# Earlier layer-norm and key preparation for later groups, and the top-two expert weights moved from the vector engine to the scalar engine

A Trainium2 kernel in raw Bass, reviewed for correctness before it was run.

## The reference

~~~python
import numpy as np
import jax
import jax.numpy as jnp
def _softmax(x, axis=-1):
    return jax.nn.softmax(x, axis=axis)
def _gelu(x):
    return jax.nn.gelu(x, approximate=True)
def _silu(x):
    return jax.nn.silu(x)
def _sigmoid(x):
    return jax.nn.sigmoid(x)
def _layernorm(x, axis=-1, eps=1e-05):
    m = jnp.mean(x, axis=axis, keepdims=True)
    v = jnp.var(x, axis=axis, keepdims=True)
    return (x - m) / jnp.sqrt(v + eps)
def _scatter_add(tgt, idx, src, axis=0):
    return tgt.at[idx].add(src)
def _segment_sum(src, seg, n):
    return jax.ops.segment_sum(src, seg, n)
kernel_name = 'mk_xattn_ffn_d1_seqx_r8_473591'
def setup_inputs(seed: int=0):
    np.random.seed(seed)
    _w = jnp.asarray
    def _rec_inputs():
        import jax
        import jax.numpy as jnp
        _rk = jax.random.key(seed)
        x = -0.0002928 + 1 * jax.random.normal(jax.random.fold_in(_rk, 1), (32, 64, 128), jnp.float32)
        _lenS = 64 - jax.random.randint(jax.random.fold_in(_rk, 7), (32,), 0, max(1, 64 // 4) + 1, jnp.int32)
        _lenS2 = 64 - jax.random.randint(jax.random.fold_in(_rk, 8), (32,), 0, max(1, 64 // 4) + 1, jnp.int32)
        _ctx_1024P = jax.random.normal(jax.random.fold_in(_rk, 11), (32, 16, 128), jnp.float32)
        _ctx_1024c = jax.random.dirichlet(jax.random.fold_in(_rk, 511), 0.3 * jnp.ones((16,), jnp.float32), (32, 64))
        _ctx_1024t = jnp.einsum('bsk,bkd->bsd', _ctx_1024c, _ctx_1024P)
        _ctx_1024t = _ctx_1024t * jax.lax.rsqrt(jnp.mean(jnp.square(_ctx_1024t)) + 1e-12) * 0.953939
        ctx_1024 = -1.39393e-06 + 0.999914 * (_ctx_1024t + 0.3 * jax.random.normal(jax.random.fold_in(_rk, 611), (32, 64, 128), jnp.float32))
        _validS = jnp.arange(64)[None, :] < _lenS[:, None]
        _validS2 = jnp.arange(64)[None, :] < _lenS2[:, None]
        _causal = jnp.tril(jnp.ones((64, 64), dtype=bool))
        mask_Bx1x1xS2_bk0 = jnp.logical_not(jnp.broadcast_to(_validS2[:, None, None, :], (32, 1, 1, 64)))
        return (x, ctx_1024, mask_Bx1x1xS2_bk0)
    x, ctx_1024, mask_Bx1x1xS2_bk0 = _rec_inputs()
    def _L0_xattn_setup():
        import jax, jax.numpy as jnp
        import numpy as np
        N_HEAD = 16
        NEG_INF = -1000000000.0
        key = jax.random.key(seed)
        ks = jax.random.split(key, 8)
        B, S, D = (2, 256, 128)
        q = jax.random.normal(ks[0], (B, S, D), dtype=jnp.float32)
        k = jax.random.normal(ks[1], (B, S, D), dtype=jnp.float32)
        v = jax.random.normal(ks[2], (B, S, D), dtype=jnp.float32)
        mask = jax.random.randint(ks[3], (B, 1, 1, S), 0, 2).astype(bool)
        init = (1.0 / np.sqrt(D)).astype(np.float32) if isinstance(np.sqrt(D), np.ndarray) else np.float32(1.0 / np.sqrt(D))
        Wq = jax.random.normal(ks[4], (D, D), dtype=jnp.float32) * init
        Wk = jax.random.normal(ks[5], (D, D), dtype=jnp.float32) * init
        Wv = jax.random.normal(ks[6], (D, D), dtype=jnp.float32) * init
        Wo = jax.random.normal(ks[7], (D, D), dtype=jnp.float32) * init
        return {'q': q, 'k': k, 'v': v, 'mask': mask, 'Wq': Wq, 'Wk': Wk, 'Wv': Wv, 'Wo': Wo}
    _L0_xattn_all = _L0_xattn_setup()
    _L0_xattn_in = {k: v for k, v in _L0_xattn_all.items() if k in ('Wq', 'Wk', 'Wv', 'Wo')}
    del _L0_xattn_all
    def _L0_ffn_setup():
        import jax, jax.numpy as jnp
        import numpy as np
        DIM = 128
        EXPERT_DIM = 64
        N_EXPERTS = 16
        TOPK = 2
        SHARED_HIDDEN = EXPERT_DIM * TOPK
        B, T = (4, 128)
        def _moe_forward(x, router_w, router_bias, up_proj, gate_proj, down_proj, sh_gate, sh_up, sh_down):
            Bb, Tt, D = x.shape
            flat = x.reshape(Bb * Tt, D)
            N = flat.shape[0]
            logits = flat @ router_w.T
            topk_scores, topk_idx = jax.lax.top_k(logits + router_bias, TOPK)
            topk_scores = jax.nn.softmax(topk_scores, axis=-1)
            combine = jnp.zeros((N, N_EXPERTS), flat.dtype)
            combine = combine.at[jnp.arange(N)[:, None], topk_idx].add(topk_scores)
            up_all = jnp.einsum('nd,kde->nke', flat, up_proj)
            gate_all = jnp.einsum('nd,kde->nke', flat, gate_proj)
            hidden = jax.nn.silu(gate_all) * up_all
            down_all = jnp.einsum('nke,ked->nkd', hidden, down_proj)
            out = jnp.einsum('nk,nkd->nd', combine, down_all)
            sh_hidden = jax.nn.silu(flat @ sh_gate.T) * (flat @ sh_up.T)
            out = out + sh_hidden @ sh_down.T
            return out.reshape(Bb, Tt, D)
        key = jax.random.key(seed)
        ks = jax.random.split(key, 9)
        std = 0.02
        return {'x': jax.random.normal(ks[0], (B, T, DIM), jnp.float32), 'router_w': jax.random.normal(ks[1], (N_EXPERTS, DIM), jnp.float32) * std, 'router_bias': jnp.zeros((N_EXPERTS,), jnp.float32), 'up_proj': jax.random.normal(ks[2], (N_EXPERTS, DIM, EXPERT_DIM), jnp.float32) * std, 'gate_proj': jax.random.normal(ks[3], (N_EXPERTS, DIM, EXPERT_DIM), jnp.float32) * std, 'down_proj': jax.random.normal(ks[4], (N_EXPERTS, EXPERT_DIM, DIM), jnp.float32) * std, 'sh_gate': jax.random.normal(ks[5], (SHARED_HIDDEN, DIM), jnp.float32) * std, 'sh_up': jax.random.normal(ks[6], (SHARED_HIDDEN, DIM), jnp.float32) * std, 'sh_down': jax.random.normal(ks[7], (DIM, SHARED_HIDDEN), jnp.float32) * std}
    _L0_ffn_all = _L0_ffn_setup()
    _L0_ffn_in = {k: v for k, v in _L0_ffn_all.items() if k in ('router_w', 'router_bias', 'up_proj', 'gate_proj', 'down_proj', 'sh_gate', 'sh_up', 'sh_down')}
    del _L0_ffn_all
    return {'x': x, 'ctx_1024': ctx_1024, 'mask_Bx1x1xS2_bk0': mask_Bx1x1xS2_bk0, 'L0_xattn_Wq': _L0_xattn_in['Wq'], 'L0_xattn_Wk': _L0_xattn_in['Wk'], 'L0_xattn_Wv': _L0_xattn_in['Wv'], 'L0_xattn_Wo': _L0_xattn_in['Wo'], 'L0_ffn_router_w': _L0_ffn_in['router_w'], 'L0_ffn_router_bias': _L0_ffn_in['router_bias'], 'L0_ffn_up_proj': _L0_ffn_in['up_proj'], 'L0_ffn_gate_proj': _L0_ffn_in['gate_proj'], 'L0_ffn_down_proj': _L0_ffn_in['down_proj'], 'L0_ffn_sh_gate': _L0_ffn_in['sh_gate'], 'L0_ffn_sh_up': _L0_ffn_in['sh_up'], 'L0_ffn_sh_down': _L0_ffn_in['sh_down']}
def reference(x, ctx_1024, mask_Bx1x1xS2_bk0, L0_xattn_Wq, L0_xattn_Wk, L0_xattn_Wv, L0_xattn_Wo, L0_ffn_router_w, L0_ffn_router_bias, L0_ffn_up_proj, L0_ffn_gate_proj, L0_ffn_down_proj, L0_ffn_sh_gate, L0_ffn_sh_up, L0_ffn_sh_down):
    import jax
    import jax.numpy as jnp
    def _L0_xattn_ref(q, k, v, mask, Wq, Wk, Wv, Wo):
        import jax, jax.numpy as jnp
        import numpy as np
        N_HEAD = 16
        NEG_INF = -1000000000.0
        B, S, D = q.shape
        dk = D // N_HEAD
        scale = dk ** (-0.5)
        def split_heads(x, W):
            return (x @ W.T).reshape(B, -1, N_HEAD, dk).transpose(0, 2, 1, 3)
        qh = split_heads(q, Wq)
        kh = split_heads(k, Wk)
        vh = split_heads(v, Wv)
        scores = jnp.einsum('bhqd,bhkd->bhqk', qh, kh) / scale
        scores = jnp.where(mask, NEG_INF, scores)
        attn = jax.nn.softmax(scores, axis=-1)
        ctx = jnp.einsum('bhqk,bhkd->bhqd', attn, vh)
        ctx = ctx.transpose(0, 2, 1, 3).reshape(B, S, D)
        return ctx @ Wo.T
    def _L0_ffn_ref(x, router_w, router_bias, up_proj, gate_proj, down_proj, sh_gate, sh_up, sh_down):
        import jax, jax.numpy as jnp
        import numpy as np
        DIM = 128
        EXPERT_DIM = 64
        N_EXPERTS = 16
        TOPK = 2
        SHARED_HIDDEN = EXPERT_DIM * TOPK
        B, T = (4, 128)
        def _moe_forward(x, router_w, router_bias, up_proj, gate_proj, down_proj, sh_gate, sh_up, sh_down):
            Bb, Tt, D = x.shape
            flat = x.reshape(Bb * Tt, D)
            N = flat.shape[0]
            logits = flat @ router_w.T
            topk_scores, topk_idx = jax.lax.top_k(logits + router_bias, TOPK)
            topk_scores = jax.nn.softmax(topk_scores, axis=-1)
            combine = jnp.zeros((N, N_EXPERTS), flat.dtype)
            combine = combine.at[jnp.arange(N)[:, None], topk_idx].add(topk_scores)
            up_all = jnp.einsum('nd,kde->nke', flat, up_proj)
            gate_all = jnp.einsum('nd,kde->nke', flat, gate_proj)
            hidden = jax.nn.silu(gate_all) * up_all
            down_all = jnp.einsum('nke,ked->nkd', hidden, down_proj)
            out = jnp.einsum('nk,nkd->nd', combine, down_all)
            sh_hidden = jax.nn.silu(flat @ sh_gate.T) * (flat @ sh_up.T)
            out = out + sh_hidden @ sh_down.T
            return out.reshape(Bb, Tt, D)
        return _moe_forward(x, router_w, router_bias, up_proj, gate_proj, down_proj, sh_gate, sh_up, sh_down)
    x = x + _L0_xattn_ref(_layernorm(x, axis=-1), ctx_1024, ctx_1024, mask_Bx1x1xS2_bk0, L0_xattn_Wq, L0_xattn_Wk, L0_xattn_Wv, L0_xattn_Wo)
    x = x + _L0_ffn_ref(_layernorm(x, axis=-1), L0_ffn_router_w, L0_ffn_router_bias, L0_ffn_up_proj, L0_ffn_gate_proj, L0_ffn_down_proj, L0_ffn_sh_gate, L0_ffn_sh_up, L0_ffn_sh_down)
    return x
_drawn_inputs = setup_inputs
def setup_inputs(seed=0):
    import zlib
    import numpy as np
    out = dict(_drawn_inputs(seed))
    spreads = {'L0_ffn_router_bias': (0.0, 0.8)}
    factors = {'L0_ffn_router_w': 8.0,
     'L0_ffn_up_proj': 8.0,
     'L0_ffn_gate_proj': 8.0,
     'L0_ffn_down_proj': 8.0,
     'L0_ffn_sh_gate': 8.0,
     'L0_ffn_sh_up': 8.0,
     'L0_ffn_sh_down': 8.0}
    for name, (base, spread) in spreads.items():
        noise = np.random.default_rng([zlib.crc32(name.encode()), seed]).standard_normal(out[name].shape)
        drawn = base * np.exp(spread * noise) if base else spread * noise
        out[name] = jnp.asarray(drawn.astype(out[name].dtype))
    for name, factor in factors.items():
        out[name] = (out[name] * factor).astype(out[name].dtype)
    return out
~~~

## The kernel before

This version passed the check below.

Parts that the change does not touch are left out, as marked.

~~~python
from contextlib import ExitStack
import numpy as np
import concourse.bass as bass
from concourse import mybir
F32 = mybir.dt.float32
F32R = mybir.dt.float32r
BF16 = mybir.dt.bfloat16
U8 = mybir.dt.uint8
U32 = mybir.dt.uint32
ALU = mybir.AluOpType
ACT = mybir.ActivationFunctionType
AX_X = mybir.AxisListType.X
P = 128
BATCHES, S, D = 32, 64, 128
HEADS, DK = 16, 8
TOKENS = BATCHES * S
TILES = TOKENS // P
BPT = P // S
HG = HEADS // 2
ROWS = HG * DK
PAIRS = HEADS // 2
DV = DK + 1
PW = 32
EXPERTS, E_DIM = 16, 64
EPAIRS = EXPERTS // 2
UNITS = EPAIRS + 1
GT = 4
GROUPS = TILES // GT
GN = GT * P
LN_EPS = 1e-5
W_MOE = 3 * UNITS * P
W_UNIT = 3 * P
W_STEP = W_MOE // TILES
W_FIRST = 4 * W_STEP
CB_BUFS = 4
SCORE_SCALE = float(DK) ** 0.5
def build_program(nc, x, x_t, ctx_t, mask_row, mask_half, mask_col, w_att, router_bias, w_moe, consts, out):
    stack = ExitStack()
    with stack:
        def sb(name, shape, dt=F32):
            return stack.enter_context(nc.sbuf_tensor(name, shape, dt))
        def sem(name):
            return stack.enter_context(nc.semaphore(name))
# ... lines 44 to 63 left out
        comb_dram = nc.dram_tensor("comb_rows", (2, EXPERTS, TOKENS // 2), F32, kind="Internal").ap()
# ... lines 65 to 124 left out
        banks = [stack.enter_context(nc.psum_tensor(f"bank{i}", [P, GN], F32)) for i in range(8)]
# ... lines 126 to 236 left out
        LEAD, TRAIL = -1, 3
        STEPS = 4
# ... lines 239 to 270 left out
        def wait_hid(eng, g, m):
# ... lines 272 to 275 left out
            else:
                eng.wait_ge(s_hid, g * EPAIRS + (m + 1))
        def combined(eng, ops, half, written):
            tiles = slice(half * TILES // 2, (half + 1) * TILES // 2)
            eng.wait_ge(s_w_top, half + 1)
            for k, dst in ((0, comb[half]), (1, comb_b[half])):
                last = ops.tensor_tensor(dst[:, :, :], dst[:, :, :],
                                         w_top[:, tiles, k].rearrange("p (o t) -> p o t", o=1)
                                         .broadcast_to([P, EXPERTS, TILES // 2]), ALU.mult)
            last.then_inc(written, 1)
            eng.wait_ge(written, 1)
            ops.tensor_tensor(comb[half][:, :, :], comb[half][:, :, :], comb_b[half][:, :, :], ALU.add).then_inc(written, 1)
        def w_slice(w, u, kind):
            c = (3 * u + kind) * P
# ... lines 290 to 292 left out
        def _(sp):
            sp.dma_start(consts_sb[:, :], consts).then_inc(s_const, 16)
            sp.dma_start(w_att_sb[:, :], w_att).then_inc(s_wproj, 16)
            for g in range(GROUPS):
                cols = slice(g * GN, (g + 1) * GN)
                sp.dma_start(ctxt_sb[:, cols], ctx_t[:, cols]).then_inc(s_ctxt[g], 16)
                if g > 0:
                    tiles = slice((g - 1) * GT, g * GT)
                    sp.dma_start(x_sb[:, tiles, :], x_view[:, tiles, :]).then_inc(s_x[g - 1], 16)
            sp.dma_start(x_sb[:, 3 * GT:, :], x_view[:, 3 * GT:, :]).then_inc(s_x[3], 16)
            sp.dma_start(w_moe_sb[:, 0:W_FIRST], w_moe[:, 0:W_FIRST]).then_inc(s_wmoe[0], 16)
            sp.dma_start(w_moe_sb[:, W_FIRST:], w_moe[:, W_FIRST:]).then_inc(s_wmoe[1], 16)
            def result_out(n):
                sp.wait_ge(s_y, n + 1)
                tiles = slice(n * GT, (n + 1) * GT) if n < GROUPS - 1 else last_half(n - (GROUPS - 1))
                sp.dma_start(out_view[:, tiles, :], x_sb[:, tiles, :]).then_inc(s_out, 16)
            def weights_out(half):
                sp.wait_ge(s_ct_sb, half + 1)
                sp.dma_start(comb_dram[half].rearrange("e (t n) -> (e t) n", n=P), comb_row[half][:, :])\
                    .then_inc(s_comb_out[half], 16)
                sp.wait_ge(s_comb_out[half], 16)
            def weights_of_pair(g, pair):
                n = g * EPAIRS + pair
# ... lines 316 to 329 left out
            for h in range(2):
                result_out(GROUPS - 1 + h)
            sp.wait_ge(s_out, 16 * (GROUPS + 1))
        @block.gpsimd
        def _(pool):
            nc.gpsimd.memset(half_sb[:, :], 0.5).then_inc(s_half, 1)
            nc.gpsimd.memset(neg_half[:, :], -0.5).then_inc(s_half, 1)
            nc.gpsimd.memset(eps_sb[:, :], LN_EPS).then_inc(s_half, 1)
# ... lines 338 to 342 left out
            pool.wait_ge(s_half, 4)
            def rstd1_of(g):
                p = g % 2
                tiles = slice(g * GT, (g + 1) * GT)
                pool.wait_ge(s_veps1, g + 1)
                nc.gpsimd.tensor_tensor(rstd1[p][:, :], veps1[p][:, :], neg_half[:, :], ALU.pow).then_inc(s_rstd1, 1)
                pool.wait_ge(s_rstd1, g + 1)
                pool.wait_ge(s_any, 2)
                nc.gpsimd.tensor_tensor(exp_scale[:, tiles], rstd1[p][:, :], any_scale[:, tiles],
                                        ALU.mult).then_inc(s_escale, 1)
            def mask_ctx(g):
                cols = slice(g * GN, (g + 1) * GN)
                pool.wait_ge(s_ctxt[g], 16)
                pool.wait_ge(s_share_row, g + 1)
                nc.gpsimd.tensor_tensor(ctxt_sb[:, cols], ctxt_sb[:, cols], share_row[:, cols],
                                        ALU.mult).then_inc(s_ctxv, 1)
            def q_block(t, p, first):
                if not first:
                    pool.wait_ge(s_score[1], t - 1)
                nc.gpsimd.tensor_tensor(
                    q_blk[p][:, :, :, :],
                    q_all[:, bass.ds(t, 1), :, :].rearrange("p o g (c s) -> p (o g) c s", c=1).broadcast_to([P, 2, BPT, S]),
                    half_mask_sb.rearrange("p (o b e) -> p o b e", o=1, e=1).broadcast_to([P, 2, BPT, S]), ALU.mult)
            def k_blocks(t, p):
                for g in range(2):
                    last = nc.gpsimd.tensor_tensor(
                        k_blk[p][:, g, :, :],
                        k_all[:, bass.ds(t, 1), g, :].broadcast_to([P, HG, S]),
                        hmask_sb.rearrange("p (h o) -> p h o", o=1).broadcast_to([P, HG, S]), ALU.mult)
                last.then_inc(s_blk, 1)
            mask_ctx(1)
            pool.wait_ge(s_const, 16)
            pool.wait_ge(s_q_sb, 1)
            pool.wait_ge(s_k_sb, 1)
            q_block(0, 0, first=True)
            k_blocks(0, 0)
            mask_ctx(2)
            rstd1_of(0)
            mask_ctx(3)
            q_block(1, 1, first=True)
            k_blocks(1, 1)
            LOW_WEIGHTS = ((0, 1, 2), (3, 4), (5, 6), (7, 8))
            def low_weights(u):
                cols = slice(u * W_UNIT, (u + 1) * W_UNIT)
                pool.wait_ge(s_w_hi, min(TILES, -(-(u + 1) * W_UNIT // W_STEP)))
                nc.gpsimd.tensor_tensor(w_lo[:, cols], w_moe_sb[:, cols], w_hi[:, cols].bitcast(F32),
                                        ALU.subtract).then_inc(s_w_lo, 1)
            def step(t, p, on):
                if isinstance(t, int) and t <= TRAIL:
                    pool.wait_ge(s_q_sb, (t + 2) // GT + 1)
                    pool.wait_ge(s_k_sb, (t + 2) // GT + 1)
                if on(-2):
                    q_block(t + 2, p, first=False)
                if on(2):
                    pool.wait_ge(s_mv2, t - 1)
                    nc.gpsimd.tensor_tensor(veps2[p][:, :], mv2[p][:, 1:2], eps_sb[:, 0:1], ALU.add).then_inc(s_veps2, 1)
                    pool.wait_ge(s_veps2, t - 1)
                    nc.gpsimd.tensor_tensor(rstd2[p][:, :], veps2[p][:, :], neg_half[:, 0:1],
                                            ALU.pow).then_inc(s_rstd2, 1)
                    pool.wait_ge(s_rstd2, t - 1)
                    pool.wait_ge(s_nmean2, t - 1)
                    nc.gpsimd.tensor_tensor(bias2[p][:, :], neg_mean2[p][:, :], rstd2[p][:, :], ALU.mult).then_inc(s_bias2, 1)
                if on(-2):
                    k_blocks(t + 2, p)
                    if isinstance(t, int) and t in (0, 2, TRAIL):
                        rstd1_of(1 + (t + 1) // 2)
                    if isinstance(t, int) and t == TRAIL:
                        pool.wait_ge(s_q_sb, GROUPS)
                        pool.wait_ge(s_k_sb, GROUPS)
                elif t - (TILES - 2) < len(LOW_WEIGHTS):
                    for u in LOW_WEIGHTS[t - (TILES - 2)]:
                        low_weights(u)
                if on(2):
                    cols = bass.ds((t - 2) * P, P)
                    pool.wait_ge(s_xt2_hi, t - 1)
                    nc.gpsimd.tensor_tensor(xt2_lo[:, cols], xt2[p][:, :], xt2_hi[:, cols].bitcast(F32),
                                            ALU.subtract).then_inc(s_xt2_lo, 1)
            pipeline(pool, step)
            for t in range(TILES, TILES + TRAIL):
                peel(step, t)
            combined(pool, nc.gpsimd, 1, s_route[1])
        @block.scalar
        def _(act):
            act.dma_start(mcol8[:, :], mask_col).then_inc(s_mask_col, 16)
            act.dma_start(mrow8[:, 0:GN], mask_row[:, 0:GN].broadcast_to([P, GN])).then_inc(s_mask_row[0], 16)
            act.dma_start(xt_sb[:, 0:GN], x_t[:, 0:GN]).then_inc(s_xtin[0], 16)
            act.wait_ge(s_half, 1)
            nc.scalar.copy(pause[:, 0:1], half_sb[:, 0:1])
            act.dma_start(mrow8[:, GN:], mask_row[:, GN:].broadcast_to([P, TOKENS - GN])).then_inc(s_mask_row[1], 16)
            for g in range(1, GROUPS):
                cols = slice(g * GN, (g + 1) * GN)
                act.dma_start(xt_sb[:, cols], x_t[:, cols]).then_inc(s_xtin[g], 16)
                if g == 1:
                    for b in range(BPT):
                        act.dma_start(mhalf8[b * ROWS:(b + 1) * ROWS, :, :].rearrange("p t s -> p (t s)"),
                                      mask_half[b:b + 1, :].broadcast_to([ROWS, TILES * S])).then_inc(s_mask_half, 16)
# ... lines 439 to 441 left out
            def shares():
# ... lines 443 to 445 left out
                for e in range(2):
                    rows = slice(e * S, (e + 1) * S)
                    nc.scalar.copy(
                        v_all[rows, :, :, :, e, DK].rearrange("p t b j -> p (t b) j"),
# ... lines 450 to 459 left out
            def values_out(g):
                act.wait_ge(s_v, g + 1)
                for b in range(BPT):
                    for e in range(2):
                        last = nc.scalar.copy(
                            v_all[e * S:(e + 1) * S, g * GT:(g + 1) * GT, b, :, e, 0:DK],
                            v_ps[b * S:(b + 1) * S, :].rearrange("p (t j e d) -> p t j e d", t=GT, e=2, d=DK)[:, :, :, e, :])
                last.then_inc(s_v_sb, 1)
            def step(t, p, on):
                q = 1 - p
                if isinstance(t, int) and t == TILES - 4:
                    tanh_of(0)
                if isinstance(t, int) and t == TILES - 1:
                    weights_to_sbuf(0)
                if isinstance(t, int) and t == 0:
                    act.wait_ge(s_wmoe[0], 16)
                if isinstance(t, int) and t == TRAIL:
                    act.wait_ge(s_wmoe[1], 16)
                if on(-1):
                    if isinstance(t, int) and t < 0:
                        act.wait_ge(s_vwide, 2)
                        act.wait_ge(s_vden, 2)
                        act.wait_ge(s_v_sb, 1)
                    elif isinstance(t, int) and t == 0:
                        act.wait_ge(s_v_sb, GROUPS)
                    nc.scalar.copy(v_blk[q][:, :, :, 0:2 * DV].rearrange("p b j w -> p (b j) w"),
                                   v_all[:, bass.ds(t + 1, 1), :, :, :, :].rearrange("p o b j e d -> p (o b j) (e d)"))\
# ... lines 487 to 494 left out
                def exponentials(g):
                    act.wait_ge(s_escale, min((t + 1) // GT + 1, GROUPS) if isinstance(t, int) else GROUPS)
                    act.wait_ge(s_sub[g], t + 2)
                    nc.scalar.activation(prob[q][:, g * GN:(g + 1) * GN], prob[q][:, g * GN:(g + 1) * GN], ACT.Exp,
                                         scale=exp_scale[:, bass.ds(t + 1, 1)]).then_inc(s_exp[g], 1)
                if on(0):
                    transposed(0)
                if on(2):
                    act.wait_ge(s_bias2, t - 1)
                    nc.scalar.activation(xn2[p][:, :], x_sb[:, bass.ds(t - 2, 1), :].rearrange("p o d -> p (o d)"),
                                         ACT.Identity, scale=rstd2[p][:, :], bias=bias2[p][:, :]).then_inc(s_xn2, 1)
                if on(1):
                    act.wait_ge(s_at, t)
                    nc.scalar.copy(att_t[q][:, :], at_ps[:, 0:P]).then_inc(s_at_sb, 1)
                if on(0):
                    transposed(1)
                if on(2):
                    act.wait_ge(s_xt2, t - 1)
                    cols = bass.ds((t - 2) * P, P)
                    nc.scalar.copy(xt2[p][:, :], tail_ps[:, 0:P])
                    nc.scalar.copy(xt2_hi[:, cols], tail_ps[:, 0:P]).then_inc(s_xt2_hi, 1)
                if on(-1):
                    exponentials(0)
                if on(0):
                    act.wait_ge(s_pvt, t + 1)
                    nc.scalar.copy(pvt_sb[:, :], pvt_ps).then_inc(s_pvt_sb, 1)
                if on(-1):
                    exponentials(1)
            def weights_to_sbuf(half):
                act.wait_ge(s_ct, half + 1)
                nc.scalar.copy(comb_row[half][:, :], ct_ps).then_inc(s_ct_sb, 1)
            def tanh_of(half):
                tiles = slice(half * TILES // 2, (half + 1) * TILES // 2)
                act.wait_ge(s_top_f, (half + 1) * TILES // 2)
                nc.scalar.activation(half_tanh[:, tiles], gap[:, tiles], ACT.Tanh, scale=0.5).then_inc(s_tanh, 1)
            for g in range(GROUPS):
                queries_out(g)
                if g == GROUPS - 2:
                    peel(step, LEAD)
                keys_out(g)
                if g == 0:
                    shares()
                values_out(g)
            def silu(g, m):
                n, r = g * UNITS + m, m % 2
                act.wait_ge(s_gate, n + 1)
                if exists(g, m, back=2):
                    act.wait_ge(s_hid_u, n - back_to_buffer(m) + 1)
                nc.scalar.activation(sig[r][:, :], gate_ps[r][:, :], ACT.Silu).then_inc(s_sig, 1)
            def high_part(g, m):
                n, k = g * UNITS + m, (m - 1) % 3
                wait_hid(act, g, m - 1)
                if exists(g, m, back=4):
                    act.wait_ge(s_down, n - 3)
                for cols in hid_pieces(g, m):
                    nc.scalar.copy(hid_hi[k][:, cols], hid[k][:, cols]).then_inc(s_hid_hi, 1)
            def slot(g, m):
                if m == 2 and exists(g, m, back=UNITS):
                    act.wait_ge(s_down, g * UNITS)
                    nc.scalar.copy(moe_t[:, :], moe_ps[:, :]).then_inc(s_moe_sb, 1)
                if exists(g, m):
                    silu(g, m)
                if exists(g, m, back=1):
                    high_part(g, m)
                if isinstance(g, int) and (g, m) == (0, UNITS - 1):
                    weights_to_sbuf(1)
            pipeline(act, step)
# ... lines 562 to 570 left out
            expert_slots(act, slot, 5)
            act.wait_ge(s_down, GROUPS * UNITS)
            for h in range(2):
                cols = slice(h * GN // 2, (h + 1) * GN // 2)
                nc.scalar.copy(moe_t[:, cols], moe_ps[:, cols]).then_inc(s_moe_sb, 1)
        @block.vector
        def _(dve):
            def norm1(g, p):
                dve.wait_ge(s_x[g], 16)
                for i in range(GT):
                    nc.vector.bn_stats(stats1[p][:, i, :], x_sb[:, g * GT + i, :]).then_inc(s_stat1, 1)
                dve.wait_ge(s_stat1, (g + 1) * GT)
                for i in range(GT):
                    last = nc.vector.bn_aggr(mv1[p][:, i, :], stats1[p][:, i, :])
                last.then_inc(s_mv1, 1)
                dve.wait_ge(s_mv1, g + 1)
                if g >= 2:
                    dve.wait_ge(s_rstd1, g - 1)
                nc.vector.tensor_scalar(veps1[p][:, :], mv1[p][:, :, 1], LN_EPS, None, ALU.add).then_inc(s_veps1, 1)
            nc.vector.memset(v_all[:, 0:TILES // 2, :, :, :, :].rearrange("p t b j e d -> p (t b j e d)"), 0.0)\
                .then_inc(s_zero[0], 1)
            dve.wait_ge(s_mask_col, 16)
            nc.vector.tensor_scalar(valid_key[:, :], mcol8[:, TILES:], -1.0, 1.0, ALU.mult, ALU.add).then_inc(s_valid, 1)
            dve.wait_ge(s_const, 16)
            dve.wait_ge(s_half, 4)
            nc.vector.tensor_tensor(centre[:, :], ident_sb, neg_mean_sb[:, :], ALU.add).then_inc(s_centre, 1)
            dve.wait_ge(s_nvalid, 1)
            nc.vector.tensor_scalar(share_top[:, :], count_ps[:, 0:BATCHES], 0.0, 1.0, ALU.is_equal,
                                    ALU.add).then_inc(s_cnt, 1)
            def share_rows(g):
                cols = slice(g * GN, (g + 1) * GN)
                nc.vector.tensor_tensor(
                    share_row[:, cols].rearrange("p (c s) -> p c s", s=S),
# ... lines 604 to 607 left out
            for b in range(BPT):
                rows = slice(b * S, (b + 1) * S)
                nc.vector.tensor_scalar(n_half[rows, :], count_half[rows, :, b], 1.0, None, ALU.max).then_inc(s_nhalf, 1)
            nc.vector.tensor_scalar(none_valid[:, :], count_ps[:, 0:BATCHES], 0.0, None, ALU.is_equal).then_inc(s_cnt, 1)
# ... lines 612 to 615 left out
            dve.wait_ge(s_ctxt[0], 16)
            nc.vector.tensor_tensor(ctxt_sb[:, 0:GN], ctxt_sb[:, 0:GN], share_row[:, 0:GN], ALU.mult).then_inc(s_ctxv0, 1)
            dve.wait_ge(s_cnt, 2)
            nc.vector.tensor_tensor(share_key[:, :], valid_key[:, :], none_valid[:, :], ALU.add).then_inc(s_share, 1)
            for b in range(BPT):
                rows = slice(b * S, (b + 1) * S)
                nc.vector.tensor_scalar(any_scale[rows, :], count_half[rows, :, b], 0.0, SCORE_SCALE, ALU.is_gt,
                                        ALU.mult).then_inc(s_any, 1)
            dve.wait_ge(s_nhalf, 2)
            nc.vector.reciprocal(inv_half[:, :], n_half[:, :]).then_inc(s_ihalf, 1)
            dve.wait_ge(s_mask_row[1], 16)
            share_rows(1)
            def keys(g):
                p = g % 2
                tiles = slice(g * GT, (g + 1) * GT)
                dve.wait_ge(s_k_raw, g + 1)
                nc.vector.tensor_reduce(key_sum[p][:, :, :], k_all[:, tiles, :, :], AX_X, ALU.add).then_inc(s_ksum, 1)
                dve.wait_ge(s_ksum, g + 1)
                if g == 0:
                    dve.wait_ge(s_ihalf, 1)
                    dve.wait_ge(s_mask_half, 32)
                nc.vector.tensor_tensor(key_mean[p][:, :, :], key_sum[p][:, :, :],
                                        inv_half[:, tiles].rearrange("p (t o) -> p t o", o=1).broadcast_to([P, GT, 2]),
                                        ALU.mult).then_inc(s_kmean, 1)
                dve.wait_ge(s_kmean, g + 1)
                nc.vector.copy_predicated(
                    k_all[:, tiles, :, :],
                    mhalf8[:, tiles, :].rearrange("p t (o s) -> p t o s", o=1).broadcast_to([P, GT, 2, S]),
                    key_mean[p][:, :, :].rearrange("p t (g o) -> p t g o", o=1).broadcast_to([P, GT, 2, S])).then_inc(s_k_sb, 1)
            def top_two(half):
                experts_marked(half)
                weights_of_two(half)
            def experts_marked(half):
                tiles = slice(half * TILES // 2, (half + 1) * TILES // 2)
                shape = [P, EXPERTS, TILES // 2]
                iota_bc = iota_sb.rearrange("p (e o) -> p e o", o=1).broadcast_to(shape)
                dve.wait_ge(s_top_f, (half + 1) * TILES // 2)
                for k, dst in ((0, comb[half]), (1, comb_b[half])):
                    nc.vector.tensor_tensor(dst[:, :, :], iota_bc,
                                            top_f[:, tiles, k].rearrange("p (o t) -> p o t", o=1).broadcast_to(shape),
                                            ALU.is_equal)
            def weights_of_two(half):
                tiles = slice(half * TILES // 2, (half + 1) * TILES // 2)
                dve.wait_ge(s_tanh, half + 1)
                for k, sign in ((0, -0.5), (1, 0.5)):
                    last = nc.vector.tensor_scalar(w_top[:, tiles, k], half_tanh[:, tiles], sign, 0.5, ALU.mult, ALU.add)
                last.then_inc(s_w_top, 1)
            def step(t, p, on):
                q = 1 - p
                if on(2):
                    x1 = x_sb[:, bass.ds(t - 2, 1), :].rearrange("p o d -> p (o d)")
                    dve.wait_ge(s_wo, t - 1)
                    nc.vector.tensor_tensor(x1, x1, wo_ps[:, 0:D], ALU.add).then_inc(s_x1, 1)
                if on(3):
                    dve.wait_ge(s_logit, t - 2)
                    nc.vector.tensor_tensor(logit[q][:, :], tail_ps[:, 0:EXPERTS], bias_sb[:, :],
                                            ALU.add).then_inc(s_logit_sb, 1)
                if on(2):
                    dve.wait_ge(s_x1, t - 1)
                    nc.vector.memset(pause[:, 4 + p:5 + p], 0.0)
                    nc.vector.bn_stats(stats2[p][:, :], x1).then_inc(s_stat2, 1)
                if on(3):
                    dve.wait_ge(s_logit_sb, t - 2)
                    nc.vector.memset(pause[:, q:q + 1], 0.0)
                    nc.vector.max(top_v[q][:, :], logit[q][:, :]).then_inc(s_top_v, 1)
                if on(2):
                    dve.wait_ge(s_stat2, t - 1)
                    nc.vector.memset(pause[:, 6 + p:7 + p], 0.0)
                    nc.vector.bn_aggr(mv2[p][:, :], stats2[p][:, :]).then_inc(s_mv2, 1)
                if on(3):
                    dve.wait_ge(s_top_v, t - 2)
                    nc.vector.memset(pause[:, 2 + q:3 + q], 0.0)
                    nc.vector.max_index(top_i[q][:, :], top_v[q][:, :], logit[q][:, :]).then_inc(s_top_i, 1)
                    tile = bass.ds(t - 3, 1)
                    nc.vector.tensor_tensor(gap[:, tile], top_v[q][:, 1:2], top_v[q][:, 0:1], ALU.subtract)
                if on(2):
                    dve.wait_ge(s_mv2, t - 1)
                    nc.vector.tensor_scalar(neg_mean2[p][:, :], mv2[p][:, 0:1], -1.0, None, ALU.mult).then_inc(s_nmean2, 1)
                if on(3):
                    dve.wait_ge(s_top_i, t - 2)
                    nc.vector.tensor_copy(top_f[:, tile, :].rearrange("p o k -> p (o k)"),
                                          top_i[q][:, 0:2]).then_inc(s_top_f, 1)
                def row_max(g):
                    dve.wait_ge(s_score[g], t + 2)
                    nc.vector.tensor_reduce(smax[q][:, g * HG:(g + 1) * HG],
                                            score_ps[g][:, :].rearrange("p (h s) -> p h s", s=S), AX_X,
                                            ALU.max).then_inc(s_max[g], 1)
                if on(-1):
                    row_max(0)
                if on(1):
                    pv = pv_ps.rearrange("p (j w) -> p j w", w=PW)[:, :, 0:2 * DV].rearrange("p j (e d) -> p j e d", e=2)
                    dve.wait_ge(s_pv, t)
                    nc.vector.reciprocal(inv_den[q][:, :].rearrange("p (j e) -> p j e", e=2), pv[:, :, :, DK]).then_inc(s_iden, 1)
                    dve.wait_ge(s_iden, t)
                    nc.vector.tensor_tensor(
                        att[q][:, :, :].rearrange("p (j e) d -> p j e d", e=2), pv[:, :, :, 0:DK],
                        inv_den[q][:, :].rearrange("p (j e o) -> p j e o", e=2, o=1).broadcast_to([P, PAIRS, 2, DK]),
                        ALU.mult).then_inc(s_att, 1)
                if on(-1):
                    for g in range(2):
                        if g == 1:
                            row_max(1)
                        dve.wait_ge(s_max[g], t + 2)
                        nc.vector.tensor_tensor(
                            prob[q][:, g * GN:(g + 1) * GN].rearrange("p (h s) -> p h s", s=S),
                            score_ps[g][:, :].rearrange("p (h s) -> p h s", s=S),
                            smax[q][:, g * HG:(g + 1) * HG].rearrange("p (h o) -> p h o", o=1).broadcast_to([P, HG, S]),
                            ALU.subtract).then_inc(s_sub[g], 1)
                if isinstance(t, int) and t == LEAD:
                    keys(1)
                    norm1(1, 1)
                if isinstance(t, int) and 0 <= t <= TRAIL:
                    g = 2 + t // 2
                    if t % 2 == 0:
                        keys(g)
                    else:
                        norm1(g, g % 2)
                if isinstance(t, int) and t == TILES - 4:
                    experts_marked(0)
                    weights_of_two(0)
                if isinstance(t, int) and t == TILES - 3:
                    combined(dve, nc.vector, 0, s_route[0])
            keys(0)
            share_rows(2)
            share_rows(3)
            norm1(0, 0)
            peel(step, LEAD)
            dve.wait_ge(s_bias, 16)
            def result(g):
                rows = x_sb[:, bass.ds(g * GT, GT), :]
                dve.wait_ge(s_yt, g + 1)
                nc.vector.tensor_tensor(rows, yt_ps[:, :].rearrange("p (t d) -> p t d", d=D), rows,
                                        ALU.add).then_inc(s_y, 1)
            def product(g, m):
                n, r = g * UNITS + m, m % 2
                dve.wait_ge(s_sig, n + 1)
                dve.wait_ge(s_up, n + 1)
                dst = hid_u[r] if m > 0 else hid[m % 3]
                nc.vector.tensor_tensor(dst[:, :], sig[r][:, :], up_ps[r][:, :], ALU.mult).then_inc(s_hid_u, 1)
            def low_part(g, m):
                n, k = g * UNITS + m, (m - 1) % 3
                if exists(g, m, back=4):
                    dve.wait_ge(s_down, n - 3)
                for h, cols in enumerate(hid_pieces(g, m)):
                    dve.wait_ge(s_hid_hi, n + h)
                    nc.vector.tensor_tensor(hid_lo[k][:, cols], hid[k][:, cols], hid_hi[k][:, cols].bitcast(F32),
                                            ALU.subtract).then_inc(s_hid_lo, 1)
            def weighted(g, m):
                n, r = g * UNITS + m, m % 2
                dve.wait_ge(s_hid_u, n + 1)
                k = (m - 1) % CB_BUFS
                dve.wait_ge(s_cb[k], 32 * (g * (EPAIRS // CB_BUFS) + (m - 1) // CB_BUFS + 1))
                nc.vector.tensor_tensor(hid[m % 3][:, :], hid_u[r][:, :], cb[k][:, :], ALU.mult).then_inc(s_hid, 1)
            def slot(g, m):
                if exists(g, m):
                    product(g, m)
                if exists(g, m, back=1):
                    low_part(g, m)
                if exists(g, m) and m > 0:
                    weighted(g, m)
                if m == 3 and exists(g, m, back=UNITS):
                    result(g - 1)
            pipeline(dve, step)
# ... lines 779 to 791 left out
            for h in range(2):
                rows = x_sb[:, last_half(h), :]
                dve.wait_ge(s_yt, GROUPS + h)
                nc.vector.tensor_tensor(rows, yt_half[h][:, 0:GN // 2].rearrange("p (t d) -> p t d", d=D), rows,
                                        ALU.add).then_inc(s_y, 1)
        @block.tensor
        def _(pe):
            def keep_busy(products):
                for _ in range(products):
                    nc.tensor.matmul(score_ps[0][:, 0:P], half_sb[:, :], half_sb[:, :], start=True, stop=True)
            pe.wait_ge(s_half, 1)
            keep_busy(9)
            pe.wait_ge(s_valid, 1)
            nc.tensor.matmul(count_ps[:, 0:BATCHES], half_sb[:, :], valid_key[:, :], start=True,
                             stop=True).then_inc(s_nvalid, 1)
            keep_busy(5)
# ... lines 808 to 810 left out
            def heads_of(out, w, src, g):
                cols = src[:, g * GN:(g + 1) * GN].rearrange("p (t b s) -> p t b s", b=BPT, s=S)
                for hg in range(2):
                    for b in range(BPT):
                        last = nc.tensor.matmul(out[b * ROWS:(b + 1) * ROWS, hg * GT * S:(hg + 1) * GT * S],
                                                w[:, hg * ROWS:(hg + 1) * ROWS], cols[:, :, b, :], start=True, stop=True)
                return last
# ... lines 818 to 824 left out
            def keys_values(g):
# ... lines 826 to 834 left out
                for i in range(GT):
                    c = g * GN + i * P
                    last = nc.tensor.matmul(v_ps[:, i * P:(i + 1) * P], ctxt_sb[:, c:c + P], wv_sb, start=True, stop=True)
                last.then_inc(s_v, 1)
            def values_as_rows(t):
                pe.wait_ge(s_pvt_sb, t + 1)
                for g in range(2):
                    last = nc.tensor.transpose(pv_ps[:, g * P:(g + 1) * P], pvt_sb[:, g * P:(g + 1) * P], ident_sb)
                last.then_inc(s_pv, 1)
            def attention_transposed(t, p):
                pe.wait_ge(s_att, t + 1)
# ... lines 846 to 857 left out
            def step(t, p, on):
                q = 1 - p
                once = isinstance(t, int)
                def transposes(h):
                    pe.wait_ge(s_exp[h], t + 1)
                    for j in range(GT):
                        c = (h * GT + j) * P
                        last = nc.tensor.transpose(pt_ps[h][:, j * P:(j + 1) * P], prob[p][:, c:c + P], ident_sb)
                    last.then_inc(s_pt[h], 1)
                def values(h):
                    pe.wait_ge(s_pt_sb[h], t + 1)
# ... lines 869 to 888 left out
                if on(1):
                    if once and t == 1:
                        pe.wait_ge(s_v_sb, GROUPS)
                        pe.wait_ge(s_q_sb, GROUPS)
                        pe.wait_ge(s_k_raw, GROUPS)
                    values_as_rows(t - 1)
                if on(0):
# ... lines 896 to 911 left out
                if on(0):
                    if once and t == 0:
                        pe.wait_ge(s_k_raw, GROUPS - 1)
                    pe.wait_ge(s_vblk, t + 1)
                    values(0)
# ... lines 917 to 929 left out
            def sums_as_rows():
                for k in range(GT):
                    last = nc.tensor.transpose(yt_ps[:, k * P:(k + 1) * P], moe_t[:, k * P:(k + 1) * P], ident_sb)
                last.then_inc(s_yt, 1)
            def weights_as_rows(half):
                pe.wait_ge(s_route[half], 2)
                nc.tensor.transpose(ct_ps, comb[half][:, :, :].rearrange("p e t -> p (e t)"), ident_sb).then_inc(s_ct, 1)
            def gate(g, m):
                n, r = g * UNITS + m, m % 2
# ... lines 939 to 961 left out
            def down(g, m):
                n = g * UNITS + m
                if exists(g, m, back=2):
# ... lines 965 to 969 left out
                    for h, cols in enumerate(hid_pieces(g, m - 1)):
                        pe.wait_ge(s_hid_lo, n - 1 + h)
                        last = three_products(moe_ps[:, cols], (w_slice(w_hi, u, 2), w_slice(w_lo, u, 2)),
                                              (hid_hi[u % 3][:, cols], hid_lo[u % 3][:, cols]), u == 0,
                                              u == UNITS - 1 and cols.stop == GN)
                    last.then_inc(s_down, 1)
                    if u == 0 and exists(g, m, back=UNITS):
                        sums_as_rows()
# ... lines 978 to 994 left out
            for h in range(2):
                pe.wait_ge(s_moe_sb, GROUPS + h)
                for k in range(GT // 2):
                    c = (h * GT // 2 + k) * P
                    last = nc.tensor.transpose(yt_half[h][:, k * P:(k + 1) * P], moe_t[:, c:c + P], ident_sb)
                last.then_inc(s_yt, 1)
def host_layout(inputs):
    a = {k: np.asarray(v) for k, v in inputs.items()}
# ... lines 1003 to 1018 left out
    iota = np.tile(np.arange(EXPERTS, dtype=np.float32), (P, 1))
# ... lines 1020 to 1027 left out
def kernel(**inputs):
# ... lines 1029 to 1032 left out
    args = {n: nc.dram_tensor(n, a.shape, mybir.dt.from_np(a.dtype), kind="ExternalInput").ap()
            for n, a in arrays.items()}
    out = nc.dram_tensor("out", (TOKENS, D), F32, kind="ExternalOutput").ap()
# ... lines 1036 to 1039 left out
~~~

## The change

The change takes work off the vector engine, which carries the attention pipeline. Group statistics and masked-key repair for the later groups are issued one step or more earlier, and the matching `rstd1_of` calls on gpsimd move to steps 0, 1 and 2. The two routing weights, 0.5 ∓ 0.5·tanh(gap/2), are now computed by the scalar engine directly after its tanh, as `ACT.Identity` with a scale of ∓0.5 and a bias of 0.5. The vector engine then only marks the chosen experts and combines the first half.

~~~diff
--- before.py
+++ after.py
@@ -403,10 +403,10 @@
                     pool.wait_ge(s_nmean2, t - 1)
                     nc.gpsimd.tensor_tensor(bias2[p][:, :], neg_mean2[p][:, :], rstd2[p][:, :], ALU.mult).then_inc(s_bias2, 1)
                 if on(-2):
                     k_blocks(t + 2, p)
-                    if isinstance(t, int) and t in (0, 2, TRAIL):
-                        rstd1_of(1 + (t + 1) // 2)
+                    if isinstance(t, int) and t < GROUPS - 1:
+                        rstd1_of(t + 1)
                     if isinstance(t, int) and t == TRAIL:
                         pool.wait_ge(s_q_sb, GROUPS)
                         pool.wait_ge(s_k_sb, GROUPS)
                 elif t - (TILES - 2) < len(LOW_WEIGHTS):
@@ -526,8 +526,13 @@
             def tanh_of(half):
                 tiles = slice(half * TILES // 2, (half + 1) * TILES // 2)
                 act.wait_ge(s_top_f, (half + 1) * TILES // 2)
                 nc.scalar.activation(half_tanh[:, tiles], gap[:, tiles], ACT.Tanh, scale=0.5).then_inc(s_tanh, 1)
+                act.wait_ge(s_tanh, half + 1)
+                for k, sign in ((0, -0.5), (1, 0.5)):
+                    last = nc.scalar.activation(w_top[:, tiles, k], half_tanh[:, tiles], ACT.Identity, scale=sign,
+                                                bias=half_sb[:, 0:1])
+                last.then_inc(s_w_top, 1)
             for g in range(GROUPS):
                 queries_out(g)
                 if g == GROUPS - 2:
                     peel(step, LEAD)
@@ -643,9 +648,8 @@
                     mhalf8[:, tiles, :].rearrange("p t (o s) -> p t o s", o=1).broadcast_to([P, GT, 2, S]),
                     key_mean[p][:, :, :].rearrange("p t (g o) -> p t g o", o=1).broadcast_to([P, GT, 2, S])).then_inc(s_k_sb, 1)
             def top_two(half):
                 experts_marked(half)
-                weights_of_two(half)
             def experts_marked(half):
                 tiles = slice(half * TILES // 2, (half + 1) * TILES // 2)
                 shape = [P, EXPERTS, TILES // 2]
                 iota_bc = iota_sb.rearrange("p (e o) -> p e o", o=1).broadcast_to(shape)
@@ -653,14 +657,8 @@
                 for k, dst in ((0, comb[half]), (1, comb_b[half])):
                     nc.vector.tensor_tensor(dst[:, :, :], iota_bc,
                                             top_f[:, tiles, k].rearrange("p (o t) -> p o t", o=1).broadcast_to(shape),
                                             ALU.is_equal)
-            def weights_of_two(half):
-                tiles = slice(half * TILES // 2, (half + 1) * TILES // 2)
-                dve.wait_ge(s_tanh, half + 1)
-                for k, sign in ((0, -0.5), (1, 0.5)):
-                    last = nc.vector.tensor_scalar(w_top[:, tiles, k], half_tanh[:, tiles], sign, 0.5, ALU.mult, ALU.add)
-                last.then_inc(s_w_top, 1)
             def step(t, p, on):
                 q = 1 - p
                 if on(2):
                     x1 = x_sb[:, bass.ds(t - 2, 1), :].rearrange("p o d -> p (o d)")
@@ -722,24 +720,24 @@
                             smax[q][:, g * HG:(g + 1) * HG].rearrange("p (h o) -> p h o", o=1).broadcast_to([P, HG, S]),
                             ALU.subtract).then_inc(s_sub[g], 1)
                 if isinstance(t, int) and t == LEAD:
                     keys(1)
-                    norm1(1, 1)
-                if isinstance(t, int) and 0 <= t <= TRAIL:
-                    g = 2 + t // 2
-                    if t % 2 == 0:
-                        keys(g)
-                    else:
-                        norm1(g, g % 2)
+                    keys(2)
+                if isinstance(t, int) and t == 0:
+                    norm1(2, 0)
+                if isinstance(t, int) and t == 1:
+                    keys(3)
+                if isinstance(t, int) and t == 2:
+                    norm1(3, 1)
                 if isinstance(t, int) and t == TILES - 4:
                     experts_marked(0)
-                    weights_of_two(0)
                 if isinstance(t, int) and t == TILES - 3:
                     combined(dve, nc.vector, 0, s_route[0])
             keys(0)
             share_rows(2)
             share_rows(3)
             norm1(0, 0)
+            norm1(1, 1)
             peel(step, LEAD)
             dve.wait_ge(s_bias, 16)
             def result(g):
                 rows = x_sb[:, bass.ds(g * GT, GT), :]
~~~

## The check

The check is the build for the chip, then a run in the instruction-level simulator with its race detector on. The run must end, and the outputs must be finite and agree with the reference within bounds. The ways it can end:

A. it passes
B. a data race: two accesses to the same memory (SBUF, PSUM or DRAM) that nothing orders, a PSUM bank conflict among them
C. a semaphore race: a wait that different increments can meet, or an increment or clear that is not ordered with a wait and can change what the wait sees
D. deadlock or hang: instructions wait on each other for ever, whether the build finds the cycle, the simulator stops, or the run times out
E. NaN or inf turns up in an output or on the way
F. wrong values: finite, but they differ from the reference by more than the check allows
G. a read of memory that was never written or still holds another tile's data, or an access out of bounds
H. the build refuses the kernel: no space, an operand or instruction that the hardware rules do not allow, or a check of the builder such as low-precision accumulation
I. the chip stops the program with an error

## The review, before the run

**Norm schedule.** `norm1` still runs for g = 0, 1, 2, 3 in that order, so the counts hold: `s_stat1` 4, 8, 12, 16 and `s_mv1` and `s_veps1` 1 to 4.
- `veps1[0]` is reused by `norm1(2, 0)` behind `s_rstd1` ≥ 1, which gpsimd gives before its pipeline.
- `veps1[1]` is reused by `norm1(3, 1)` behind `s_rstd1` ≥ 2, given in gpsimd step 0.
- gpsimd steps 0, 1 and 2 wait for `s_veps1` ≥ 2, 3 and 4. DVE gives these before LEAD, at the end of step 0 and at the end of step 2.
- DVE step 2 needs scores of tile 3, whose blocks gpsimd builds in step 1. `bias2` precedes `rstd1_of(3)` in gpsimd step 2, so no cycle closes.
- The test `t < GROUPS - 1` would also accept −1, but gpsimd shows no LEAD peel; it builds blocks 0 and 1 by hand.

**Key schedule.** `keys(2)` now sits at the end of DVE's LEAD step and waits for `s_k_raw` ≥ 3. The scalar engine reaches `keys_out(2)` after its own LEAD step, which needs only `s_sub` ≥ 1 from DVE, and those subtractions precede `keys(2)`. `keys(3)` at t = 1 waits for `s_k_raw` ≥ 4; `keys_out(3)` precedes the scalar engine's step 0. Reuse of `key_sum` and `key_mean` is on one engine, behind its own waits for `s_ksum` and `s_kmean`, as before. No deadlock found.

**Scalar weights.** The arithmetic is the same. The Identity calls wait for `s_tanh`, and `half_sb` is covered by the early `act.wait_ge(s_half, 1)`. `w_top` itself is ordered for both consumers by `s_w_top`. The dtype of `half_sb` is not shown, which leaves a small build risk for the bias.

**What `s_w_top` ordered besides `w_top`.** `combined` has one entry wait, `eng.wait_ge(s_w_top, half + 1)`. It then reads and overwrites `comb[half]` and `comb_b[half]`. Those buffers are written on DVE by the two `ALU.is_equal` operations in `experts_marked`, which carry no `then_inc`. Before the change, DVE raised `s_w_top` after those writes, so one increment published marks and weights together. Now the scalar engine raises it.

*Half 0.* Marks are written by DVE at t = 12 and `combined(dve, nc.vector, 0, ...)` runs on DVE at t = 13. Between them DVE waits for its own later increments, such as `s_x1`. This is safe.

*Half 1.* `combined(pool, nc.gpsimd, 1, s_route[1])` runs on gpsimd.
- Its wait for `s_w_top` ≥ 2 leads back to `tanh_of(1)`, which waits for `s_top_f` ≥ 16.
- DVE gives the sixteenth `s_top_f` in step 18. `experts_marked(1)` comes later, since it waits for the same count.
- gpsimd's last earlier waits on DVE belong to step 17 (`s_mv2`, `s_nmean2`); its step 18 has no work.
- Hidden scalar code cannot supply the missing edge through later DVE work. In the passing version DVE blocked on `s_tanh` right after these marks, so `tanh_of(1)` could not depend on anything DVE does afterwards.

The Trainium skill's architecture page says engines run in parallel and are ordered only through semaphores. The DVE writes of `comb[1]` and `comb_b[1]` are therefore unordered with gpsimd's reads and in-place writes. Timing may often favour DVE, with two short operations against a tanh and two Identities, but a race detector looks for the missing edge.

The least trusted place is the entry wait of `combined` for half 1. A semaphore raised by DVE after `experts_marked(1)`, and waited for by gpsimd, would close it.

Chances: A 6%, B 82%, C 2%, D 3%, E 0.5%, F 2%, G 0.5%, H 3.5%, I 0.5%.

Forecast: B

## The result

The version read memory that it had not written, or went out of bounds.

~~~text
RuntimeError: Attempt to read data for sbuf tensor comb1 (id: 103) accessed memory that's uninitialized
~~~

## The repair

A later version passed the same check. Against the failing version:

~~~diff
--- before.py
+++ after.py
@@ -195,18 +195,19 @@
         s_w_lo = sem("s_w_lo")
         s_logit = sem("s_logit")
         s_logit_sb = sem("s_logit_sb")
         s_top_v = sem("s_top_v")
         s_top_i = sem("s_top_i")
         s_top_f = sem("s_top_f")
         s_route = [sem(f"s_route{h}") for h in range(2)]
         s_tanh = sem("s_tanh")
         s_w_top = sem("s_w_top")
+        s_marked = sem("s_marked")
         s_ct = sem("s_ct")
         s_ct_sb = sem("s_ct_sb")
         s_gate = sem("s_gate")
         s_up = sem("s_up")
         s_comb_out = [sem(f"s_comb_out{h}") for h in range(2)]
         s_cb = [sem(f"s_cb{k}") for k in range(CB_BUFS)]
         s_sig = sem("s_sig")
         s_hid_u = sem("s_hid_u")
         s_hid = sem("s_hid")
@@ -272,18 +273,19 @@
             if m == 0:
                 eng.wait_ge(s_hid_u, g * UNITS + 1)
             elif m > 0:
                 eng.wait_ge(s_hid, g * EPAIRS + m)
             else:
                 eng.wait_ge(s_hid, g * EPAIRS + (m + 1))
         def combined(eng, ops, half, written):
             tiles = slice(half * TILES // 2, (half + 1) * TILES // 2)
             eng.wait_ge(s_w_top, half + 1)
+            eng.wait_ge(s_marked, half + 1)
             for k, dst in ((0, comb[half]), (1, comb_b[half])):
                 last = ops.tensor_tensor(dst[:, :, :], dst[:, :, :],
                                          w_top[:, tiles, k].rearrange("p (o t) -> p o t", o=1)
                                          .broadcast_to([P, EXPERTS, TILES // 2]), ALU.mult)
             last.then_inc(written, 1)
             eng.wait_ge(written, 1)
             ops.tensor_tensor(comb[half][:, :, :], comb[half][:, :, :], comb_b[half][:, :, :], ALU.add).then_inc(written, 1)
         def w_slice(w, u, kind):
             c = (3 * u + kind) * P
@@ -649,21 +651,22 @@
                     key_mean[p][:, :, :].rearrange("p t (g o) -> p t g o", o=1).broadcast_to([P, GT, 2, S])).then_inc(s_k_sb, 1)
             def top_two(half):
                 experts_marked(half)
             def experts_marked(half):
                 tiles = slice(half * TILES // 2, (half + 1) * TILES // 2)
                 shape = [P, EXPERTS, TILES // 2]
                 iota_bc = iota_sb.rearrange("p (e o) -> p e o", o=1).broadcast_to(shape)
                 dve.wait_ge(s_top_f, (half + 1) * TILES // 2)
                 for k, dst in ((0, comb[half]), (1, comb_b[half])):
-                    nc.vector.tensor_tensor(dst[:, :, :], iota_bc,
-                                            top_f[:, tiles, k].rearrange("p (o t) -> p o t", o=1).broadcast_to(shape),
-                                            ALU.is_equal)
+                    last = nc.vector.tensor_tensor(
+                        dst[:, :, :], iota_bc, top_f[:, tiles, k].rearrange("p (o t) -> p o t", o=1).broadcast_to(shape),
+                        ALU.is_equal)
+                last.then_inc(s_marked, 1)
             def step(t, p, on):
                 q = 1 - p
                 if on(2):
                     x1 = x_sb[:, bass.ds(t - 2, 1), :].rearrange("p o d -> p (o d)")
                     dve.wait_ge(s_wo, t - 1)
                     nc.vector.tensor_tensor(x1, x1, wo_ps[:, 0:D], ALU.add).then_inc(s_x1, 1)
                 if on(3):
                     dve.wait_ge(s_logit, t - 2)
                     nc.vector.tensor_tensor(logit[q][:, :], tail_ps[:, 0:EXPERTS], bias_sb[:, :],
~~~

## Which parts matter

Each of these was run through the same check:

- only the part of the repair at lines 204 to 204 (from `s_ct = sem("s_ct")`) of the failing version: read memory that it had not written, or went out of bounds, as before
- the repair without its part at lines 281 to 281 (from `for k, dst in ((0, comb[half]), (1, comb_b[half])):`) of the failing version: read memory that it had not written, or went out of bounds, as before
- the repair without its part at lines 658 to 660 (from `nc.vector.tensor_tensor(dst[:, :, :], iota_bc,`) of the failing version: deadlocked ("DeadlockException: Deadlock detected! / simulate(): machine quiescent with 34 timeline(s) still parked — deadlock: /   core 0 I-1617: parked on SemWait { wait: SyncWait { sync_type: semaphore, id: 197, ant_name: Some("s_marked"), wait_mode: sem_ge_imm, wait_value: Some(1), wait_reg: None }, receive_overhead_ns: 7 }")

## Why

**The fault.** In the failing version `combined` starts with a single wait, `eng.wait_ge(s_w_top, half + 1)`. It then reads `comb[half]` and `comb_b[half]` and overwrites them in place. The marks it reads come from the two `ALU.is_equal` operations of `experts_marked` on the vector engine, which signal nothing.

Before the change that wait was enough. `top_two` ran `experts_marked(half)` and then `weights_of_two(half)` on the vector engine. The `s_w_top` increment therefore followed the marks in one queue, and it published the weights and the marks together. The change moved the increment into `tanh_of` on the scalar engine, so it now publishes `w_top` only.

**How the message arises.** For half 1 the order is as follows.
- The vector engine raises `s_top_f` once in each step with `on(3)`, t = 3 to 18. The count reaches 16 at t = 18.
- Two parties wait for that count: `tanh_of(1)` on the scalar engine, and the marks of half 1 on the vector engine.
- The scalar engine finishes the tanh and the two Identity operations and raises `s_w_top` to 2.
- gpsimd, at `combined(pool, nc.gpsimd, 1, s_route[1])`, passes its only entry wait and issues the k = 0 multiply, which reads `comb[1]`.
- The marks were not all there, so the simulator reported an uninitialized read of `comb1`.

The message does not name the reading instruction. In the printed code the other readers of `comb[1]` come later: the addition waits for `written`, and the transpose waits for `s_route[1]` to reach 2.

Half 0 did not trip this check. Both `experts_marked(0)` (t = 12) and `combined(dve, nc.vector, 0, s_route[0])` (t = 13) are on the vector engine, ahead of the step that raises `s_top_f` to 16.

**What the repair does.** It declares `s_marked`, raises it on the second `is_equal` of each half, and makes `combined` wait for `s_marked` to reach half + 1. gpsimd now waits for 2, which only the second run of `experts_marked` gives. This restores the lost order, so it is a cure and does not merely silence the checker.

**What the runs of parts show.**
- The declaration alone fails as before.
- The increment without the wait fails as before, so the wait is needed.
- The wait without the increment deadlocks on `s_marked` at value 1. That value belongs to half 0, the vector engine's own wait at t = 13. The increment it needs would have come from `experts_marked(0)` at t = 12, earlier in the same queue. Nothing raises the semaphore at all, so this is an unmet wait and not a cycle.

The wait and the increment are therefore both needed, and both use the semaphore that the third part declares. The new schedule of `norm1`, `keys` and `rstd1_of`, and the Identity operations on the scalar engine, stay unchanged in the passing version and are not the cause.

**Not settled.** The calls that start the marks and the tanh of half 1 are in lines left out. The evidence does not show by how much gpsimd was ahead.

## On a chip

Yes. A chip that starts gpsimd early would multiply whatever bytes `comb[1]` and `comb_b[1]` hold, and the vector engine's later marks could overwrite the products, so the tokens of tiles 8 to 15 could get wrong expert weights, depending on timing, and nothing in the kernel would report it. This rests on the code and on the Trainium skill's page "Trainium Architecture — The Big Picture", which states that engines run in parallel, are synchronized only through semaphores, and that unsynchronized access to the same memory is a real hazard; not run on a chip.

## The review in hindsight

The review found the cause and the place: the entry wait of `combined` for half 1, which no longer covers the marks. The deciding step was "Now the scalar engine raises it", followed by tracing gpsimd's wait back through `tanh_of(1)` to `s_top_f`. It also named the repair in substance.

It chose B where the result is G. The step that went wrong is "Timing may often favour DVE, with two short operations against a tanh and two Identities, but a race detector looks for the missing edge". This leaned on the buffer often being filled in time, although the place of the call that marks half 1 was not in view, and it assumed the race detector would be the first to object.

The printed code offered a warning. The only plain writer of `comb[1]` visible is the one `experts_marked` run for half 1, and everything in `combined` reads it first. Unless a line left out fills it, an early reader would therefore find bytes never written, which the simulator refuses at the read. G deserved far more than 0.5%.

## What to carry to other kernels

When an operation and its semaphore increment move to another engine, list everything the old increment published by queue order, not only the buffer it was attached to. Check that each write that a waiter relied on silently is still covered by an increment that follows its completion and by a matching wait; the runs of parts show that here neither half was enough alone. Where the unordered write is the first ever to its buffer, the missing order can appear as an uninitialized read before any race is reported.
